# A change to a kernel

A Trainium2 kernel in raw Bass. Each change is traced through the code before it is run; then its result is given, and at the end why.

## The reference

~~~python
import numpy as np
import jax
import jax.numpy as jnp
def _softmax(x, axis=-1):
    return jax.nn.softmax(x, axis=axis)
def _gelu(x):
    return jax.nn.gelu(x, approximate=True)
def _silu(x):
    return jax.nn.silu(x)
def _sigmoid(x):
    return jax.nn.sigmoid(x)
def _layernorm(x, axis=-1, eps=1e-05):
    m = jnp.mean(x, axis=axis, keepdims=True)
    v = jnp.var(x, axis=axis, keepdims=True)
    return (x - m) / jnp.sqrt(v + eps)
def _scatter_add(tgt, idx, src, axis=0):
    return tgt.at[idx].add(src)
def _segment_sum(src, seg, n):
    return jax.ops.segment_sum(src, seg, n)
kernel_name = 'mk_xattn_ffn_d1_seqx_r4_d5590e'
def setup_inputs(seed: int=0):
    np.random.seed(seed)
    _w = jnp.asarray
    def _rec_inputs():
        import jax
        import jax.numpy as jnp
        _rk = jax.random.key(seed)
        x = -0.000125 + 0.9999 * jax.random.normal(jax.random.fold_in(_rk, 1), (4, 1024, 256), jnp.float32)
        _lenS = 1024 - jax.random.randint(jax.random.fold_in(_rk, 7), (4,), 0, max(1, 1024 // 4) + 1, jnp.int32)
        _lenS2 = 77 - jax.random.randint(jax.random.fold_in(_rk, 8), (4,), 0, max(1, 77 // 4) + 1, jnp.int32)
        _ctx_768P = jax.random.normal(jax.random.fold_in(_rk, 11), (4, 16, 192), jnp.float32)
        _ctx_768c = jax.random.dirichlet(jax.random.fold_in(_rk, 511), 0.3 * jnp.ones((16,), jnp.float32), (4, 77))
        _ctx_768t = jnp.einsum('bsk,bkd->bsd', _ctx_768c, _ctx_768P)
        _ctx_768t = _ctx_768t * jax.lax.rsqrt(jnp.mean(jnp.square(_ctx_768t)) + 1e-12) * 0.953939
        ctx_768 = 0.00272024 + 0.999456 * (_ctx_768t + 0.3 * jax.random.normal(jax.random.fold_in(_rk, 611), (4, 77, 192), jnp.float32))
        return (x, ctx_768)
    x, ctx_768 = _rec_inputs()
    def _L0_xattn_setup():
        import jax, jax.numpy as jnp
        import numpy as np
        QUERY_DIM = 256
        CONTEXT_DIM = 192
        HEADS = 8
        DIM_HEAD = 64
        INNER = HEADS * DIM_HEAD
        key = jax.random.key(seed)
        ks = jax.random.split(key, 7)
        B, S, L = (8, 1024, 77)
        x = jax.random.normal(ks[0], (B, S, QUERY_DIM), dtype=jnp.float32)
        context = jax.random.normal(ks[1], (B, L, CONTEXT_DIM), dtype=jnp.float32)
        Wq = jax.random.normal(ks[2], (QUERY_DIM, INNER), dtype=jnp.float32) * QUERY_DIM ** (-0.5)
        Wk = jax.random.normal(ks[3], (CONTEXT_DIM, INNER), dtype=jnp.float32) * CONTEXT_DIM ** (-0.5)
        Wv = jax.random.normal(ks[4], (CONTEXT_DIM, INNER), dtype=jnp.float32) * CONTEXT_DIM ** (-0.5)
        Wo = jax.random.normal(ks[5], (INNER, QUERY_DIM), dtype=jnp.float32) * INNER ** (-0.5)
        bo = jax.random.normal(ks[6], (QUERY_DIM,), dtype=jnp.float32) * 0.01
        return {'x': x, 'context': context, 'Wq': Wq, 'Wk': Wk, 'Wv': Wv, 'Wo': Wo, 'bo': bo}
    _L0_xattn_all = _L0_xattn_setup()
    _L0_xattn_in = {k: v for k, v in _L0_xattn_all.items() if k in ('Wq', 'Wk', 'Wv', 'Wo', 'bo')}
    del _L0_xattn_all
    def _L0_ffn_setup():
        import jax, jax.numpy as jnp
        import numpy as np
        NUM_EXPERTS = 8
        TOP_K = 2
        key = jax.random.key(seed)
        ks = jax.random.split(key, 5)
        B, L, E, H, N = (2, 512, 256, 512, NUM_EXPERTS)
        return {'x': jax.random.normal(ks[0], (B, L, E), dtype=jnp.float32), 'gate_kernel': jax.random.normal(ks[1], (E, N), dtype=jnp.float32) / np.sqrt(E), 'w0_kernel': jax.random.normal(ks[2], (N, E, H), dtype=jnp.float32) / np.sqrt(E), 'w1_kernel': jax.random.normal(ks[3], (N, E, H), dtype=jnp.float32) / np.sqrt(E), 'wo_kernel': jax.random.normal(ks[4], (N, H, E), dtype=jnp.float32) / np.sqrt(H)}
    _L0_ffn_all = _L0_ffn_setup()
    _L0_ffn_in = {k: v for k, v in _L0_ffn_all.items() if k in ('gate_kernel', 'w0_kernel', 'w1_kernel', 'wo_kernel')}
    del _L0_ffn_all
    return {'x': x, 'ctx_768': ctx_768, 'L0_xattn_Wq': _L0_xattn_in['Wq'], 'L0_xattn_Wk': _L0_xattn_in['Wk'], 'L0_xattn_Wv': _L0_xattn_in['Wv'], 'L0_xattn_Wo': _L0_xattn_in['Wo'], 'L0_xattn_bo': _L0_xattn_in['bo'], 'L0_ffn_gate_kernel': _L0_ffn_in['gate_kernel'], 'L0_ffn_w0_kernel': _L0_ffn_in['w0_kernel'], 'L0_ffn_w1_kernel': _L0_ffn_in['w1_kernel'], 'L0_ffn_wo_kernel': _L0_ffn_in['wo_kernel']}
def reference(x, ctx_768, L0_xattn_Wq, L0_xattn_Wk, L0_xattn_Wv, L0_xattn_Wo, L0_xattn_bo, L0_ffn_gate_kernel, L0_ffn_w0_kernel, L0_ffn_w1_kernel, L0_ffn_wo_kernel):
    import jax
    import jax.numpy as jnp
    def _L0_xattn_ref(x, context, Wq, Wk, Wv, Wo, bo):
        import jax, jax.numpy as jnp
        import numpy as np
        QUERY_DIM = 256
        CONTEXT_DIM = 192
        HEADS = 8
        DIM_HEAD = 64
        INNER = HEADS * DIM_HEAD
        B, S, _ = x.shape
        L = context.shape[1]
        scale = DIM_HEAD ** (-0.5)
        q = (x @ Wq).reshape(B, S, HEADS, DIM_HEAD).transpose(0, 2, 1, 3)
        k = (context @ Wk).reshape(B, L, HEADS, DIM_HEAD).transpose(0, 2, 1, 3)
        v = (context @ Wv).reshape(B, L, HEADS, DIM_HEAD).transpose(0, 2, 1, 3)
        attn = jnp.einsum('bhsd,bhld->bhsl', q, k) * scale
        attn = jax.nn.softmax(attn, axis=-1)
        out = jnp.einsum('bhsl,bhld->bhsd', attn, v)
        out = out.transpose(0, 2, 1, 3).reshape(B, S, INNER)
        return out @ Wo + bo
    def _L0_ffn_ref(x, gate_kernel, w0_kernel, w1_kernel, wo_kernel):
        import jax, jax.numpy as jnp
        import numpy as np
        NUM_EXPERTS = 8
        TOP_K = 2
        B, L, E = x.shape
        gate_logits = jnp.einsum('ble,en->bln', x, gate_kernel)
        top_k_weights, top_k_indices = jax.lax.top_k(gate_logits, TOP_K)
        softmax_probs = jax.nn.softmax(top_k_weights.astype(jnp.float32), axis=-1)
        weights = jnp.zeros_like(gate_logits)
        b_idx = jnp.arange(B)[:, None, None]
        l_idx = jnp.arange(L)[:, None]
        weights = weights.at[b_idx, l_idx, top_k_indices].set(softmax_probs)
        layer_w0 = jnp.einsum('ble,neh->blnh', x, w0_kernel)
        layer_w1 = jnp.einsum('ble,neh->blnh', x, w1_kernel)
        layer_mult = jax.nn.silu(layer_w0) * layer_w1
        intermediate = jnp.einsum('blnh,nhe->blne', layer_mult, wo_kernel)
        output = jnp.einsum('blne,bln->ble', intermediate, weights)
        return output
    x = x + _L0_xattn_ref(_layernorm(x, axis=-1), ctx_768, L0_xattn_Wq, L0_xattn_Wk, L0_xattn_Wv, L0_xattn_Wo, L0_xattn_bo)
    x = x + _L0_ffn_ref(_layernorm(x, axis=-1), L0_ffn_gate_kernel, L0_ffn_w0_kernel, L0_ffn_w1_kernel, L0_ffn_wo_kernel)
    return x
_drawn_inputs = setup_inputs
def setup_inputs(seed=0):
    import zlib
    import numpy as np
    out = dict(_drawn_inputs(seed))
    spreads = {}
    factors = {}
    for name, (base, spread) in spreads.items():
        noise = np.random.default_rng([zlib.crc32(name.encode()), seed]).standard_normal(out[name].shape)
        drawn = base * np.exp(spread * noise) if base else spread * noise
        out[name] = jnp.asarray(drawn.astype(out[name].dtype))
    for name, factor in factors.items():
        out[name] = (out[name] * factor).astype(out[name].dtype)
    return out
~~~

## The kernel

This version passes the check below. Parts that the changes do not touch are left out, as marked.

~~~python
from contextlib import ExitStack
import concourse.bass as bass
from concourse import mybir
P = 128
def xattn_moe(nc, x_in, ctx_in, wq_in, wk_in, wv_in, wo_in, bo_in, gate_in, w0_in, w1_in, w2_in, out):
    f32, f16 = mybir.dt.float32, mybir.dt.float16
    i32, u32 = mybir.dt.int32, mybir.dt.uint32
    ALU, ACT, AX = mybir.AluOpType, mybir.ActivationFunctionType, mybir.AxisListType
    NB, S, D = x_in.shape
    L, C = ctx_in.shape[1:]
    INNER = wq_in.shape[1]
    DH = 64
    H = INNER // DH
    E, _, F = w0_in.shape
    TOPK = 2
    T = NB * S
    NT = T // P
    NW = NT // 2
    TPB = S // P
    KD = D // P
    KF = F // P
    NP = H // 2
    HL = H * L
    HALF = HL // 2
    KL = -(-HL // P)
    LAST = HL - (KL - 1) * P
    PAIR = 2 * L
    CR = C - P
    REGION = T + P
    NF = TOPK * NT + E - 1
# ... lines 31 to 38 stand in the diff
    SA = 16.0
# ... lines 40 to 46 stand in the diff
            return stack.enter_context(nc.sbuf_tensor(name, shape, dt))
        def sem(name):
            return stack.enter_context(nc.semaphore(name))
# ... lines 50 to 56 stand in the diff
        region = sb("region", [P, E])
        iota_j = sb("iota_j", [1, NF])
        token = sb("token", [P, NT])
        gate = sb("gate", [P, KD, E])
        a_hi = sb("a_hi", [P, NB, KD, HL], f16)
        a_lo = sb("a_lo", [P, NB, KD, HL], f16)
        b_hi = sb("b_hi", [P, NB, KL, D], f16)
        b_lo = sb("b_lo", [P, NB, KL, D], f16)
        x = sb("x", [P, NT, D])
# ... lines 66 to 71 left out
        xT_hi = sb("xT_hi", [P, 2, D], f16)
        xT_lo = sb("xT_lo", [P, 2, D], f16)
# ... lines 74 to 78 left out
        pT_hi = sb("pT_hi", [P, 2, KL * P], f16)
        pT_lo = sb("pT_lo", [P, 2, KL * P], f16)
        stats2 = sb("stats2", [P, 2, 6])
        mv2 = sb("mv2", [P, 2, 2, 2])
        ve2 = sb("ve2", [P, 2, 2])
        ln2 = sb("ln2", [P, 2, 2])
# ... lines 85 to 91 stand in the diff
        arg8 = sb("arg8", [P, 2, 2, 8], u32)
        chosen = sb("chosen", [P, 2, 2, TOPK, E])
        mask = sb("mask", [P, 2, 2, E], f16)
        seen = sb("seen", [P, 2, 2, E], f16)
        row_of = sb("row_of", [P, 2, 2, E])
        row_ch = sb("row_ch", [P, 2, 2, TOPK, E])
        row_at = sb("row_at", [P, 2, 2, TOPK], u32)
# ... lines 99 to 101 left out
        share = sb("share", [P, 2, 2, TOPK])
        share_ch = sb("share_ch", [P, 2, 2, TOPK, E])
# ... lines 104 to 109 left out
        tab_e = sb("tab_e", [1, NF], i32)
        tab_row = sb("tab_row", [1, NF], i32)
# ... lines 112 to 134 left out
        bo = early("hi", [1, D])
        pad_i = early("hi", [P, 1]).bitcast(i32)
        token_i = early("hi", [P, NT]).bitcast(i32)
        iota_j_i = early("hi", [1, NF]).bitcast(i32)
        wq = early("lo", [P, KD, INNER])
        wqT = early("lo", [P, NP, D])
        wk = early("lo", [P, 2, INNER])
        wv = early("lo", [P, 2, INNER])
        wo = early("lo", [P, NP, D])
# ... lines 144 to 165 stand in the diff
        pr_ready pT_ready phi_ready plo_ready y_ready x1_ready x1_stored st_ready mv_ready ve_ready ln2_ready
        r2_ready nt_chain xn2_ready x2T_ready x2T_copied gate_ready logit_ready max8_ready
# ... lines 168 to 180 stand in the diff
                eng.wait_ge(semaphore, n)
        def one(tile, i):
# ... lines 183 to 189 stand in the diff
                def pair(o):
                    w = (i - o) // 2
                    return (w, w % 2) if (i - o) % 2 == 0 and 0 <= w < NW else None
# ... lines 193 to 199 left out
                    def pair(o, q=q):
                        h = (q - o) // 2
                        return (ii * 2 + h, h % 2) if (q - o) % 2 == 0 else None
# ... lines 203 to 226 left out
        def _(sp):
# ... lines 228 to 232 left out
            sp.dma_start(wv[0:CR, 1, :], wv_in[P:C, :]).then_inc(s["wv_loaded"], 16)
            xs = x_in.rearrange("b s d -> (b s) d").rearrange("(t p) d -> p t d", p=P)
            for n in range(4):
                if n == 1:
                    sp.dma_start(wo[:, :, :], wo_in.rearrange("(k p) n -> p k n", p=P)).then_inc(s["wo_loaded"], 16)
                    sp.dma_start(gate[:, :, :], gate_in.rearrange("(k p) n -> p k n", p=P)).then_inc(s["small_loaded"], 16)
                    sp.dma_start(bo[:, :], bo_in.rearrange("(a n) -> a n", a=1)).then_inc(s["small_loaded"], 16)
                sp.dma_start(x[:, n * TX:(n + 1) * TX, :], xs[:, n * TX:(n + 1) * TX, :]).then_inc(x_loaded[n], 16)
            w_src = [w0_in.rearrange("e (k p) f -> e p k f", p=P), w1_in.rearrange("e (k p) f -> e p k f", p=P),
                     w2_in.rearrange("e (k p) f -> e p k f", p=P)]
            w_dst = [stage[:, m * KD * F:(m + 1) * KD * F].rearrange("p (k f) -> p k f", k=k) for m, k in enumerate((KD, KD, KF))]
            for m in range(3):
                sp.dma_start(w_dst[m], w_src[m][0]).then_inc(w_loaded[m], 16)
# ... lines 246 to 252 stand in the diff
                    sp.wait_ge(s["x1_ready"], t + 1)
                    sp.dma_start(out[bass.ds(t * P, P), :], one(x, t)).then_inc(s["x1_stored"], 16)
                if part(-1) and part(-1)[1] > 0 and (part(3) or not isinstance(i, int)):
                    ex, quarter = part(-1)
                    m = quarter - 1
                    sp.wait_ge(s["w_lo_ready"], ex * 4 + (m + 2))
                    sp.dma_start(w_dst[m], w_src[m][bass.ds(ex + 1, 1)].rearrange("e p k f -> (e p) k f")).then_inc(w_loaded[m], 16)
            attend(sp, body)
            sp.wait_ge(s["table_ready"], 1)
            for n in range(E // 2):
                r = sp.value_load(tab_pad[0:1, n:n + 1], min_val=0, max_val=SPARE - P)
                sp.dma_start(xg[bass.ds(r, P), :], pad[:, :]).then_inc(s["pad_filled"], 16)
            sp.wait_ge(s["pad_filled"], 16 * E)
# ... lines 266 to 279 stand in the diff
        @block.gpsimd
        def _(pool):
            nc.gpsimd.memset(ident[:, :], 0.0)
# ... lines 283 to 285 left out
            nc.gpsimd.memset(pad[:, :], 0.0)
            nc.gpsimd.memset(rows[:, :, :, :], 0.0)
# ... lines 288 to 290 left out
            nc.gpsimd.iota(iota_j_i[:, :], pattern=[[1, NF]], base=0, channel_multiplier=0)
            nc.gpsimd.iota(token_i[:, :], pattern=[[P, NT]], base=0, channel_multiplier=1)
            nc.gpsimd.iota(pad_i[:, :], pattern=[[0, 1]], base=T, channel_multiplier=1).then_inc(s["consts_ready"], 1)
            pool.wait_ge(s["consts_ready"], 1)
            nc.gpsimd.affine_select(out=ident[:, :], in_=ident[:, :], compare_op=ALU.not_equal, fill=1.0, base=0,
                                    pattern=[[-1, P]], channel_multiplier=1).then_inc(s["consts_ready"], 1)
# ... lines 297 to 299 left out
            nc.gpsimd.tensor_copy(iota_e[:, :], iota_e_i[:, :])
# ... lines 301 to 309 stand in the diff
                    rows[:, wp, tile, :], None).then_inc(scattered[wp], 16)
            def body(i, q, live, pair, part):
                if live(-1):
                    t, sl = i - 1, (q + 1) % 2
                    pool.wait_ge(s["rtot_ready"], t + 1)
                    nc.gpsimd.tensor_tensor(
                        prob[:, sl, :].rearrange("p (h l) -> p h l", h=H), prob[:, sl, :].rearrange("p (h l) -> p h l", h=H),
# ... lines 317 to 322 stand in the diff
                    scatter(wp, 0, 0)
# ... lines 324 to 326 left out
                if pair(8):
# ... lines 328 to 330 left out
                    nc.gpsimd.tensor_tensor(diff[:, wp, :], max8[:, wp, :, 1:2].rearrange("p t a -> p (t a)"),
                                            max8[:, wp, :, 0:1].rearrange("p t a -> p (t a)"), ALU.subtract).then_inc(s["diff_ready"], 1)
                    pool.wait_ge(s["mask_ready"], w + 1)
                    need(pool, s["seen_ready"], w)
                    nc.gpsimd.tensor_tensor(seen[:, wp, 1, :], seen[:, wp, 0, :], mask[:, wp, 0, :], ALU.add).then_inc(s["seen_mid"], 1)
# ... lines 336 to 344 stand in the diff
                    pool.wait_ge(s["share_ready"], w + 1)
                    nc.gpsimd.tensor_tensor(share[:, wp, :, 1:2].rearrange("p t k -> p (t k)"), expd[:, wp, :],
                                            share[:, wp, :, 0:1].rearrange("p t k -> p (t k)"), ALU.mult).then_inc(s["share_chain"], 1)
                    pool.wait_ge(s["share_chain"], w * 2 + 1)
# ... lines 349 to 376 stand in the diff
                        yo[:, sl, :], None, compute_op=ALU.add).then_inc(added[sl], 16)
            experts(pool, fbody)
        @block.scalar
        def _(act):
            nc.scalar.preload_act_table_set("natural_log_exp_and_others")
            for n, (what, m, k) in enumerate(jobs):
                act.wait_ge(s["setup_done_pe"], n + 1)
                bank = ps[:, n % 8, :]
                if what == "ctxT":
                    rows_n = P if m == 0 else CR
                    nc.scalar.activation(ctxT[0:rows_n, m, :], bank[0:rows_n, 0:NB * L], ACT.Copy).then_inc(s["setup_copied"], 1)
                elif what == "wqT":
                    nc.scalar.activation(wqT[:, 2 * m:2 * m + 2, :].rearrange("p a d -> p (a d)"), bank[:, :], ACT.Copy).then_inc(s["setup_copied"], 1)
# ... lines 390 to 408 left out
            def body(i, q, live, pair, part):
# ... lines 410 to 413 left out
                if live(0):
# ... lines 415 to 418 left out
                    for h in range(H):
                        b, at = h // (H // 2), h % (H // 2) * L
                        last = nc.scalar.activation(prob[:, sl, h * L:(h + 1) * L], ps[:, BS + b, at:at + L], ACT.Exp,
# ... lines 422 to 430 left out
                if live(2):
# ... lines 432 to 434 left out
                    nc.scalar.activation(xT_hi[:, sl, :], ps[:, BX, 0:D], ACT.Copy).then_inc(s["xhi_ready"], 1)
                if live(3):
                    t, sl = i + 3, (q + 1) % 2
                    need(act, s["xT_ready"], t - 1)
                    nc.scalar.activation(xn[:, sl, :], one(x, t), ACT.Identity, bias=nmr1[:, bass.ds(t, 1)],
                                         scale=rstd1[:, bass.ds(t, 1)]).then_inc(s["xn_ready"], 1)
                if part(0):
                    ex = part(0)[0]
                    for m in {0: (0,), 1: (0, 1), 2: (1, 2), 3: (2,)}[q]:
                        act.wait_ge(w_loaded[m], ex * 16 + 16)
                    nc.scalar.activation(one(w_hi, ex * 4 + q), stage[:, q * WPART:(q + 1) * WPART], ACT.Copy, scale=SW).then_inc(s["w_hi_ready"], 1)
                if pair(6):
                    w, wp = pair(6)
# ... lines 448 to 453 stand in the diff
                    nc.scalar.activation(ln2[:, wp, :], ve2[:, wp, :], ACT.Ln).then_inc(s["ln2_ready"], 1)
                    act.wait_ge(s["ln2_ready"], w + 1)
                    nc.scalar.activation(r2[:, wp, :], ln2[:, wp, :], ACT.Exp, scale=-0.5).then_inc(s["r2_ready"], 1)
# ... lines 457 to 459 left out
            for n in range(E // 2, E):
# ... lines 461 to 487 stand in the diff
            v = nc.vector
            def low(n):
                what, m, k = jobs[n]
                dve.wait_ge(s["setup_hi"], n - COPIES + 1)
                bank = ps[:, n % 8, :]
                if what == "A":
                    v.scalar_tensor_tensor(a_lo[:, :, k, m * L:(m + 1) * L], bank[:, 0:NB * L].rearrange("p (b l) -> p b l", b=NB), SA,
                                           a_hi[:, :, k, m * L:(m + 1) * L], ALU.mult, ALU.subtract).then_inc(s["setup_lo"], 1)
                else:
                    v.scalar_tensor_tensor(b_lo[:, m, k, :], bank[:, 0:D], SA, b_hi[:, m, k, :], ALU.mult, ALU.subtract).then_inc(s["setup_lo"], 1)
# ... lines 498 to 538 left out
            def body(i, q, live, pair, part):
# ... lines 540 to 544 left out
                if pair(8):
# ... lines 546 to 548 left out
                    for n in range(2):
                        last = v.tensor_tensor(chosen[:, wp, n, :, :], iota_e[:, :].unsqueeze(1).to_broadcast([P, TOPK, E]),
# ... lines 551 to 572 left out
                if live(-3):
                    t = i - 3
                    dve.wait_ge(s["y_ready"], t + 1)
                    v.scalar_tensor_tensor(one(x, t), ps[:, BY, 0:D], 1.0 / (SA * SP_), one(x, t), ALU.mult, ALU.add).then_inc(s["x1_ready"], 1)
                if live(1):
                    t, sl = i + 1, (q + 1) % 2
                    dve.wait_ge(s["xhi_ready"], t + 1)
                    v.tensor_tensor(xT_lo[:, sl, :], ps[:, BX, 0:D], xT_hi[:, sl, :], ALU.subtract).then_inc(s["xlo_ready"], 1)
                if live(-3):
                    t, sl = i - 3, (q + 1) % 2
                    dve.wait_ge(s["x1_ready"], t + 1)
                    dve.sem_inc(s["issued_dve"], 1)
                    v.bn_stats(stats2[:, sl, :], one(x, t)).then_inc(s["st_ready"], 1)
# ... lines 586 to 594 stand in the diff
                    ex, quarter = part(-1)
                    dve.wait_ge(s["w_hi_ready"], ex * 4 + (quarter + 1))
                    v.scalar_tensor_tensor(one(w_lo, ex * 4 + quarter), stage[:, quarter * WPART:(quarter + 1) * WPART], SW,
                                           one(w_hi, ex * 4 + quarter), ALU.mult, ALU.subtract).then_inc(s["w_lo_ready"], 1)
                if pair(8):
                    w, wp = pair(8)
                    dve.wait_ge(s["rank_ready"], w + 1)
                    v.tensor_tensor(row_of[:, wp, :, :], ps[:, BG, 2 * E:4 * E].rearrange("p (n e) -> p n e", n=2),
# ... lines 603 to 671 left out
            link3(v.tensor_tensor(past[:, :, :], iota_j[:, :].unsqueeze(2).to_broadcast([1, NF, E]),
                                  ends[:, :].unsqueeze(1).to_broadcast([1, NF, E]), ALU.is_ge))
            link3(v.tensor_reduce(eid[:, :], past[:, :, :], AX.X, ALU.add))
            link3(v.tensor_tensor(past[:, :, :], iota_e[0:1, :].unsqueeze(1).to_broadcast([1, NF, E]),
                                  eid[:, :].unsqueeze(2).to_broadcast([1, NF, E]), ALU.is_equal))
            link3(v.tensor_tensor(past[:, :, :], past[:, :, :], off[:, :].unsqueeze(1).to_broadcast([1, NF, E]), ALU.mult))
            link3(v.tensor_reduce(rowj[:, :], past[:, :, :], AX.X, ALU.add))
            link3(v.tensor_scalar(spare[:, :], eid[:, :], float(E), float(SPARE - SURE * P), ALU.is_equal, ALU.mult))
            link3(v.tensor_tensor(rowj[:, :], rowj[:, :], spare[:, :], ALU.add))
            link3(v.scalar_tensor_tensor(tab_row[:, :], iota_j[:, :], float(P), rowj[:, :], ALU.mult, ALU.add))
# ... lines 682 to 701 stand in the diff
            mm, tr = nc.tensor.matmul, nc.tensor.transpose
            pe.wait_ge(s["consts_ready"], 2)
            made = {}
            for n, (what, m, k) in enumerate(jobs):
                if what not in made:
# ... lines 707 to 710 left out
                    if what == "B":
                        pe.wait_ge(s["small_loaded"], 32)
                        pe.wait_ge(s["consts_ready"], 3)
# ... lines 714 to 720 left out
                bank = ps[:, n % 8, :]
                if what == "ctxT":
                    w = P if m == 0 else CR
                    for b in range(NB):
                        last = tr(bank[0:w, b * L:(b + 1) * L], ctx[:, b, m * P:m * P + w], ident[0:L, 0:L])
                elif what == "wqT":
                    for g in range(512 // P):
                        hp, kd = 2 * m + g // KD, g % KD
                        last = tr(bank[:, g * P:(g + 1) * P], wq[:, kd, hp * P:(hp + 1) * P], ident[:, :])
                elif what in ("kT", "vT"):
                    w = wk if what == "kT" else wv
                    mm(bank[:, 0:NB * L], w[:, 0, m * P:(m + 1) * P], ctxT[:, 0, :], start=True, stop=False)
                    last = mm(bank[:, 0:NB * L], w[0:CR, 1, m * P:(m + 1) * P], ctxT[0:CR, 1, :], start=False, stop=True)
                elif what == "A":
                    lo = m % 2 * DH
                    last = mm(bank[:, 0:NB * L], wqT[lo:lo + DH, m // 2, k * P:(k + 1) * P], kT[lo:lo + DH, m // 2, :], start=True, stop=True)
                else:
# ... lines 738 to 740 left out
                    for p in pairs:
                        c0 = P + k * P - p * PAIR
                        last = mm(bank[:, 0:D], vT[:, p, m, c0:c0 + P], wo[:, p, :], start=(p == pairs[0] and k > 0), stop=(p == pairs[-1]))
# ... lines 744 to 750 left out
            def body(i, q, live, pair, part):
                if live(0):
# ... lines 753 to 755 left out
                    for half in range(2):
                        need(pe, s[("e_half", "e_ready")[half]], t)
                        cols = slice(half * HALF, (half + 1) * HALF)
                        for k in range(KD):
                            ks = slice(k * P, (k + 1) * P)
                            last = split_product(
# ... lines 762 to 772 left out
                if pair(7):
# ... lines 774 to 776 left out
                    for n in range(2):
                        for k in range(KD):
                            last = mm(ps[:, BG, n * E:(n + 1) * E], x2T[:, n, k * P:(k + 1) * P], gate[:, k, :], start=(k == 0), stop=(k == KD - 1))
                    last.then_inc(s["gate_ready"], 1)
                if live(-2):
# ... lines 782 to 785 left out
                    for c in range(KL):
                        w = P if c < KL - 1 else LAST
                        cs = slice(c * P, (c + 1) * P)
                        last = split_product(
# ... lines 790 to 801 left out
                if live(2):
                    t, sl = i + 2, q % 2
                    pe.wait_ge(s["xn_ready"], t + 1)
                    need(pe, s["xlo_ready"], t)
                    for k in range(KD):
                        last = tr(ps[:, BX, k * P:(k + 1) * P], xn[:, sl, k * P:(k + 1) * P], ident[:, :])
                    last.then_inc(s["xT_ready"], 1)
                if pair(6):
                    w, wp = pair(6)
                    pe.wait_ge(s["xn2_ready"], w + 1)
# ... lines 812 to 818 stand in the diff
            pe.wait_ge(s["seen_ready"], NW)
            mm(ps[:, BG, 0:E], ones[:, :], seen[:, NW % 2, 0, :], start=True, stop=True).then_inc(s["cnt_ready"], 1)
            pe.wait_ge(s["table_ready"], 1)
# ... lines 822 to 863 stand in the diff
_INS = ["x", "ctx_768", "L0_xattn_Wq", "L0_xattn_Wk", "L0_xattn_Wv", "L0_xattn_Wo", "L0_xattn_bo",
        "L0_ffn_gate_kernel", "L0_ffn_w0_kernel", "L0_ffn_w1_kernel", "L0_ffn_wo_kernel"]
# ... lines 866 to 880 left out
~~~

## The check

Each version is built for the chip and then run in the instruction-level simulator with its race detector on. The run must end, and the outputs must be finite and agree with the reference within bounds. A version can fail by a data race, a semaphore race, a deadlock, NaN or inf, wrong values, a read of memory that it has not written, or a refusal by the build. The simulator fills memory that was never written with NaN and refuses most reads of bytes that still belong to an earlier tile.

## Change 1, to the kernel above

~~~diff
--- before.py
+++ after.py
@@ -31,8 +31,8 @@
     SURE = TOPK * NT
     SPARE = E * REGION
     ROWS = SPARE + (NF - SURE) * P
-    TOKEN = D + E
-    ROW = D + 2 * E
+    NOTE = 2 * E
+    ROW = 2 * D + 2 * NOTE
     WPART = (KD * F * 2 + KF * D) // 4
     EPS = 1e-5
     SCALE = DH ** -0.5
@@ -40,7 +40,7 @@
     SP_ = 256.0
     SW = 64.0
     SH = 4.0
-    xg = nc.dram_tensor("expert_rows", [ROWS, ROW], f32, kind="Internal").ap()
+    xg = nc.dram_tensor("expert_rows", [ROWS, ROW], f16, kind="Internal").ap()
     stack = ExitStack()
     with stack:
         def sb(name, shape, dt=f32):
@@ -50,7 +50,7 @@
         ident = sb("ident", [P, P])
         before = sb("before", [P, P], f16)
         ones = sb("ones", [P, P], f16)
-        pad = sb("pad", [P, ROW])
+        pad = sb("pad", [P, ROW], f16)
         iota_e_i = sb("iota_e_i", [P, E], i32)
         iota_e = sb("iota_e", [P, E])
         region_i = sb("region_i", [P, E], i32)
@@ -85,7 +85,8 @@
         r2 = sb("r2", [P, 2, 2])
         nt2 = sb("nt2", [P, 2, 2])
         rstd2 = sb("rstd2", [P, 2, 2])
-        rows = sb("rows", [P, 2, 2, ROW])
+        xn2 = sb("xn2", [P, 2, D])
+        rows = sb("rows", [P, 2, 2, ROW], f16)
         x2T = sb("x2T", [P, 2, D])
         logit = sb("logit", [P, 2, 2, E])
         max8 = sb("max8", [P, 2, 2, 8])
@@ -144,22 +145,20 @@
         PADDED = P + PAIR + P
         vT = early("lo", [P, NP, NB, PADDED])
         stage = sb("stage", [P, WE])
-        gT_hi = xT_hi
-        gT_lo = xT_lo
-        hT_hi = pT_hi
-        hT_lo = pT_lo
-        xin = stage[:, 0:2 * ROW].rearrange("p (s d) -> p s d", s=2)
-        silu = stage[:, 2 * ROW:2 * ROW + F]
-        hid = stage[:, 2 * ROW + F:2 * ROW + 3 * F].rearrange("p (s f) -> p s f", s=2)
-        yo = stage[:, 2 * ROW + 3 * F:2 * ROW + 3 * F + 2 * D].rearrange("p (s d) -> p s d", s=2)
+        silu = stage[:, 0:F]
+        hid = stage[:, F:3 * F].rearrange("p (s f) -> p s f", s=2)
+        yo = stage[:, 3 * F:3 * F + 2 * D].rearrange("p (s d) -> p s d", s=2)
+        halves = stage[:, 3 * F + 2 * D:5 * F + 2 * D].bitcast(f16).rearrange("p (s n) -> p s n", s=2)
+        gT = a_hi[:, 0:2, :, :].rearrange("p b k n -> p (b k n)")[:, 0:4 * D].rearrange("p (s c n) -> p s c n", s=2, n=P)
+        hT = a_hi[:, 2:4, :, :].rearrange("p b k n -> p (b k n)")[:, 0:4 * F].rearrange("p (s c n) -> p s c n", s=2, n=P)
+        notes = a_lo[:, :, :, :].rearrange("p b k n -> p (b k n)")[:, 0:NF * 2 * NOTE]
+        note = notes.bitcast(f32)
         past = prob[0:1, 0, 0:NF * E].rearrange("p (j e) -> p j e", e=E)
         eid, rowj, spare = (prob[0:1, 1, n * NF:(n + 1) * NF] for n in range(3))
-        weight = sb("weight", [P, NF])
-        row_token = sb("row_token", [P, NF])
         target = sb("target", [P, 2, 1], u32)
         ps = stack.enter_context(nc.psum_tensor("ps", [P, 8, 512], f32))
         BX, BS, BP, BY, BT, BG = 0, 1, 3, 5, 6, 7
-        FA, FB, FX, FH, FO = 1, 2, 0, 3, 5
+        FA, FB, FO = 0, 2, 4
         names = """consts_ready ctx_loaded wk_loaded wq_loaded wv_loaded wo_loaded small_loaded vT_zeroed
         setup_done_pe setup_copied setup_hi setup_lo ln1_stats ln1_chain ln1_ve ln1_r0 ln1_act ln1_ready
         xn_ready xT_ready xhi_ready xlo_ready scores_ready max_ready bias_ready e_half e_ready rtot_ready
@@ -168,13 +167,14 @@
         arg8_ready chosen_ready mask_ready seen_mid seen_ready diff_ready expd_ready rank_ready row_chain rows_ready
         one_e_ready share_ready share_chain payload_ready w_hi_ready w_lo_ready
         issued_pool issued_dve cnt_ready table_chain table_ready pad_filled spare_filled
-        fxT_ready fhi_ready flo_ready up_a_ready up_b_ready silu_ready hid_ready hT_ready hhi_ready
-        hlo_ready down_ready yo_ready meta_ready target_ready""".split()
+        up_a_ready up_b_ready silu_ready hid_ready hhi_ready
+        hlo_ready down_ready yo_ready target_ready xn2_hi rows_filled""".split()
         s = {n: sem(n) for n in names}
         x_loaded = [sem(f"x_loaded{n}") for n in range(4)]
         w_loaded = [sem(f"w_loaded{n}") for n in range(3)]
         scattered = [sem(f"scattered{n}") for n in range(2)]
         xin_loaded = [sem(f"xin_loaded{n}") for n in range(2)]
+        hT_loaded = [sem(f"hT_loaded{n}") for n in range(2)]
         added = [sem(f"added{n}") for n in range(2)]
         def need(eng, semaphore, n):
             if not isinstance(n, int) or n > 0:
@@ -183,7 +183,7 @@
             return tile[:, bass.ds(i, 1), :].rearrange("p a n -> p (a n)")
         A_FIRST, A_LAST = -3, 2 * (NW - 1) + 9
         A_LOOP = (12, NT - 4)
-        F_FIRST, F_LAST = -1, NF + 1
+        F_FIRST, F_LAST = 0, NF + 1
         F_LOOP = (2, 2 + (NF - 4) // 2 * 2)
         def attend(eng, body):
             def straight(i):
@@ -246,7 +246,7 @@
             sp.wait_ge(s["consts_ready"], 3)
             for n in range(NF - SURE):
                 sp.dma_start(xg[SPARE + n * P:SPARE + (n + 1) * P, :], pad[:, :]).then_inc(s["spare_filled"], 16)
-            sp.dma_start(out[T:T + P, :], pad[:, 0:D]).then_inc(s["spare_filled"], 16)
+            sp.dma_start(out[T:T + P, :], pad[:, 0:2 * D].bitcast(f32)).then_inc(s["spare_filled"], 16)
             def body(i, q, live, pair, part):
                 if live(-3):
                     t = i - 3
@@ -266,14 +266,21 @@
             sp.wait_ge(s["spare_filled"], 16 * (NF - SURE + 1))
             for n in range(2):
                 sp.wait_ge(scattered[n], 16 * 2 * TOPK * NW // 2)
+            def load(t, sl):
+                r = sp.value_load(tab_row[0:1, bass.ds(t, 1)], min_val=0, max_val=ROWS - P)
+                sp.dma_start_transpose(gT[:, sl, :, :], xg[bass.ds(r, P), 0:2 * D]).then_inc(xin_loaded[sl], 16)
+                sp.dma_start(notes[:, bass.ds(t * (2 * NOTE), 2 * NOTE)], xg[bass.ds(r, P), 2 * D:ROW]).then_inc(xin_loaded[sl], 16)
             def fbody(i, q, live):
                 if live(2):
-                    t, sl = i + 2, q
-                    r = sp.value_load(tab_row[0:1, bass.ds(t, 1)], min_val=0, max_val=ROWS - P)
-                    need(sp, s["fxT_ready"], t - 1)
-                    need(sp, s["meta_ready"], t - 1)
-                    sp.dma_start(xin[:, sl, :], xg[bass.ds(r, P), :]).then_inc(xin_loaded[sl], 16)
-            fbody(-2, 0, lambda c: c == 2)
+                    sp.wait_ge(s["up_b_ready"], i + 1)
+                    load(i + 2, q)
+                if live(0):
+                    t, sl = i, q
+                    sp.wait_ge(s["hlo_ready"], t + 1)
+                    need(sp, s["down_ready"], t - 1)
+                    sp.dma_start_transpose(hT[:, sl, :, :], halves[:, sl, :]).then_inc(hT_loaded[sl], 16)
+            for t in range(2):
+                load(t, t)
             experts(sp, fbody)
             for n in range(2):
                 sp.wait_ge(added[n], 16 * ((NF + 1 - n) // 2))
@@ -301,9 +308,11 @@
             nc.gpsimd.tensor_copy(region[:, :], region_i[:, :])
             nc.gpsimd.tensor_copy(iota_j[:, :], iota_j_i[:, :])
             nc.gpsimd.tensor_copy(token[:, :], token_i[:, :])
-            nc.gpsimd.tensor_copy(pad[:, TOKEN:TOKEN + 1], pad_i[:, :]).then_inc(s["consts_ready"], 1)
+            nc.gpsimd.tensor_copy(pad[:, 2 * D:ROW].bitcast(f32)[:, E:E + 1], pad_i[:, :]).then_inc(s["consts_ready"], 1)
             nc.gpsimd.memset(vT[:, :, :, :], 0.0).then_inc(s["vT_zeroed"], 1)
             pool.wait_ge(s["consts_ready"], 3)
+            def rows_note(wp):
+                return rows[:, wp, :, 2 * D:ROW].bitcast(f32)
             def scatter(wp, tile, k):
                 nc.gpsimd.indirect_dma_start(
                     xg[:, :], bass.IndirectOffsetOnAxis(ap=row_at[:, wp, tile, k:k + 1], axis=0),
@@ -317,6 +326,7 @@
                         rtot[:, sl, :].unsqueeze(2).to_broadcast([P, H, L]), ALU.mult).then_inc(s["pr_ready"], 1)
                 if pair(9):
                     w, wp = pair(9)
+                    pool.wait_ge(s["rows_filled"], w + 1)
                     pool.wait_ge(s["payload_ready"], w + 1)
                     pool.wait_ge(s["rows_ready"], w + 1)
                     pool.sem_inc(s["issued_pool"], 1)
@@ -336,9 +346,9 @@
                     pool.wait_ge(s["seen_mid"], w + 1)
                     need(pool, s["rank_ready"], w)
                     nc.gpsimd.tensor_tensor(seen[:, 1 - wp, 0, :], seen[:, wp, 1, :], mask[:, wp, 1, :], ALU.add).then_inc(s["seen_ready"], 1)
-                    pool.wait_ge(s["xn2_ready"], w + 1)
-                    pool.sem_inc(s["issued_pool"], 1)
-                    nc.gpsimd.tensor_copy(rows[:, wp, :, TOKEN:TOKEN + 1].rearrange("p t a -> p (t a)"), token[:, bass.ds(w * 2, 2)])
+                    pool.wait_ge(s["xn2_hi"], w + 1)
+                    nc.gpsimd.tensor_tensor(rows[:, wp, :, D:2 * D], xn2[:, :, :], rows[:, wp, :, 0:D], ALU.subtract).then_inc(s["rows_filled"], 1)
+                    nc.gpsimd.tensor_copy(rows_note(wp)[:, :, E:E + 1].rearrange("p t a -> p (t a)"), token[:, bass.ds(w * 2, 2)])
                 if pair(8):
                     w, wp = pair(8)
                     pool.wait_ge(s["expd_ready"], w + 1)
@@ -349,28 +359,22 @@
                     nc.gpsimd.tensor_tensor(share_ch[:, wp, :, :, :], chosen[:, wp, :, :, :],
                                             share[:, wp, :, :].unsqueeze(3).to_broadcast([P, 2, TOPK, E]), ALU.mult).then_inc(s["share_chain"], 1)
                     pool.wait_ge(s["share_chain"], w * 2 + 2)
-                    nc.gpsimd.tensor_tensor(rows[:, wp, :, D:D + E], share_ch[:, wp, :, 0, :], share_ch[:, wp, :, 1, :],
+                    nc.gpsimd.tensor_tensor(rows_note(wp)[:, :, 0:E], share_ch[:, wp, :, 0, :], share_ch[:, wp, :, 1, :],
                                             ALU.add).then_inc(s["payload_ready"], 1)
             attend(pool, body)
             pool.wait_ge(s["table_ready"], 1)
             pool.wait_ge(s["x1_stored"], 16 * NT)
             pool.wait_ge(s["spare_filled"], 16 * (NF - SURE + 1))
             def fbody(i, q, live):
-                if live(1):
-                    t, sl = i + 1, 1 - q
-                    ex = pool.value_load(tab_e[0:1, bass.ds(t, 1)], min_val=0, max_val=E - 1)
-                    pool.wait_ge(xin_loaded[sl], t * 8 + (16 - 8 * sl))
-                    pool.sem_inc(s["issued_pool"], 1)
-                    nc.gpsimd.tensor_copy(weight[:, bass.ds(t, 1)], xin[:, sl, bass.ds(ex + D, 1)])
-                    nc.gpsimd.tensor_copy(row_token[:, bass.ds(t, 1)], xin[:, sl, TOKEN:TOKEN + 1]).then_inc(s["meta_ready"], 1)
                 if live(-2):
                     t, sl = i - 2, q
-                    need(pool, added[1 - sl], t * 8 + 8 * sl)
-                    pool.wait_ge(s["meta_ready"], t + 1)
+                    pool.wait_ge(s["up_b_ready"], t + 1)
+                    need(pool, added[sl], (t - sl) * 8)
                     pool.sem_inc(s["issued_pool"], 1)
-                    nc.gpsimd.tensor_copy(target[:, sl, :], row_token[:, bass.ds(t, 1)]).then_inc(s["target_ready"], 1)
+                    nc.gpsimd.tensor_copy(target[:, sl, :], note[:, bass.ds(t * NOTE + E, 1)]).then_inc(s["target_ready"], 1)
                     pool.wait_ge(s["target_ready"], t + 1)
                     pool.wait_ge(s["yo_ready"], t + 1)
+                    need(pool, added[1 - sl], t * 8 + 8 * sl)
                     pool.sem_inc(s["issued_pool"], 1)
                     nc.gpsimd.indirect_dma_start(
                         out[:, :], bass.IndirectOffsetOnAxis(ap=target[:, sl, :], axis=0),
@@ -448,6 +452,11 @@
                     act.wait_ge(s["x2T_ready"], w + 1)
                     need(act, s["gate_ready"], w)
                     nc.scalar.activation(x2T[:, :, :].rearrange("p n d -> p (n d)"), ps[:, BT, :], ACT.Copy).then_inc(s["x2T_copied"], 1)
+                if pair(7):
+                    w, wp = pair(7)
+                    act.wait_ge(s["xn2_ready"], w + 1)
+                    need(act, scattered[wp], (w - wp) * (8 * 2 * TOPK))
+                    nc.scalar.activation(rows[:, wp, :, 0:D], xn2[:, :, :], ACT.Copy).then_inc(s["xn2_hi"], 1)
                 if pair(4):
                     w, wp = pair(4)
                     act.wait_ge(s["ve_ready"], w + 1)
@@ -461,27 +470,20 @@
                 r = act.value_load(tab_pad[0:1, n:n + 1], min_val=0, max_val=SPARE - P)
                 act.dma_start(xg[bass.ds(r, P), :], pad[:, :]).then_inc(s["pad_filled"], 16)
             def fbody(i, q, live):
-                if live(-1):
-                    t, sl = i - 1, 1 - q
-                    act.wait_ge(s["hT_ready"], t + 1)
-                    need(act, s["down_ready"], t - 1)
-                    nc.scalar.activation(hT_hi[:, sl, 0:F], ps[:, FH, :], ACT.Copy).then_inc(s["hhi_ready"], 1)
                 if live(0):
-                    t = i
+                    t, sl = i, q
                     act.wait_ge(s["up_a_ready"], t + 1)
                     need(act, s["hid_ready"], t)
-                    nc.scalar.activation(silu, ps[:, FA, :], ACT.Silu, scale=1.0 / SW).then_inc(s["silu_ready"], 1)
-                if live(1):
-                    t, sl = i + 1, 1 - q
-                    act.wait_ge(s["fxT_ready"], t + 1)
-                    need(act, s["up_b_ready"], t - 1)
-                    nc.scalar.activation(gT_hi[:, sl, :], ps[:, FX, 0:D], ACT.Copy).then_inc(s["fhi_ready"], 1)
-                if live(-1):
-                    t, sl = i - 1, 1 - q
+                    nc.scalar.activation(silu, ps[:, FA + sl, :], ACT.Silu, scale=1.0 / SW).then_inc(s["silu_ready"], 1)
+                    act.wait_ge(s["hid_ready"], t + 1)
+                    need(act, hT_loaded[sl], (t - sl) * 8)
+                    nc.scalar.activation(halves[:, sl, 0:F], hid[:, sl, :], ACT.Copy).then_inc(s["hhi_ready"], 1)
+                if live(-2):
+                    t, sl = i - 2, q
+                    ex = act.value_load(tab_e[0:1, bass.ds(t, 1)], min_val=0, max_val=E - 1)
                     act.wait_ge(s["down_ready"], t + 1)
-                    act.wait_ge(s["meta_ready"], t + 1)
                     need(act, added[sl], (t - sl) * 8)
-                    nc.scalar.activation(yo[:, sl, :], ps[:, FO, 0:D], ACT.Copy, scale=weight[:, bass.ds(t, 1)]).then_inc(s["yo_ready"], 1)
+                    nc.scalar.activation(yo[:, sl, :], ps[:, FO + sl, 0:D], ACT.Copy, scale=note[:, bass.ds(t * NOTE + ex, 1)]).then_inc(s["yo_ready"], 1)
             experts(act, fbody)
         @block.vector
         def _(dve):
@@ -586,9 +588,10 @@
                 if pair(6):
                     w, wp = pair(6)
                     dve.wait_ge(s["nt_chain"], w * 3 + 3)
-                    need(dve, scattered[wp], (w - wp) * (8 * 2 * TOPK))
+                    need(dve, s["rows_filled"], w)
+                    need(dve, s["x2T_ready"], w)
                     for n in range(2):
-                        last = v.tensor_scalar(rows[:, wp, n, 0:D], one(x, w * 2 + n), mv2[:, wp, n, 0:1], rstd2[:, wp, n:n + 1],
+                        last = v.tensor_scalar(xn2[:, n, :], one(x, w * 2 + n), mv2[:, wp, n, 0:1], rstd2[:, wp, n:n + 1],
                                                ALU.subtract, ALU.mult)
                     last.then_inc(s["xn2_ready"], 1)
                 if part(-1):
@@ -682,20 +685,13 @@
             link3(v.tensor_scalar(tab_e[:, :], eid[:, :], float(E - 1), None, ALU.min))
             v.tensor_tensor(tab_pad[:, :], cnt[:, :], region[0:1, :], ALU.add).then_inc(s["table_ready"], 1)
             def fbody(i, q, live):
-                if live(-1):
-                    t, sl = i - 1, 1 - q
-                    dve.wait_ge(s["hhi_ready"], t + 1)
-                    v.tensor_tensor(hT_lo[:, sl, 0:F], ps[:, FH, :], hT_hi[:, sl, 0:F], ALU.subtract).then_inc(s["hlo_ready"], 1)
                 if live(0):
                     t, sl = i, q
                     dve.wait_ge(s["up_b_ready"], t + 1)
                     dve.wait_ge(s["silu_ready"], t + 1)
-                    need(dve, s["hT_ready"], t - 1)
-                    v.scalar_tensor_tensor(hid[:, sl, :], ps[:, FB, :], SH / SW, silu, ALU.mult, ALU.mult).then_inc(s["hid_ready"], 1)
-                if live(1):
-                    t, sl = i + 1, 1 - q
-                    dve.wait_ge(s["fhi_ready"], t + 1)
-                    v.tensor_tensor(gT_lo[:, sl, :], ps[:, FX, 0:D], gT_hi[:, sl, :], ALU.subtract).then_inc(s["flo_ready"], 1)
+                    v.scalar_tensor_tensor(hid[:, sl, :], ps[:, FB + sl, :], SH / SW, silu, ALU.mult, ALU.mult).then_inc(s["hid_ready"], 1)
+                    dve.wait_ge(s["hhi_ready"], t + 1)
+                    v.tensor_tensor(halves[:, sl, F:2 * F], hid[:, sl, :], halves[:, sl, 0:F], ALU.subtract).then_inc(s["hlo_ready"], 1)
             experts(dve, fbody)
         @block.tensor
         def _(pe):
@@ -812,7 +808,7 @@
                     need(pe, s["x2T_copied"], w)
                     for n in range(2):
                         for k in range(KD):
-                            last = tr(ps[:, BT, (n * KD + k) * P:(n * KD + k + 1) * P], rows[:, wp, n, k * P:(k + 1) * P], ident[:, :])
+                            last = tr(ps[:, BT, (n * KD + k) * P:(n * KD + k + 1) * P], xn2[:, n, k * P:(k + 1) * P], ident[:, :])
                     last.then_inc(s["x2T_ready"], 1)
             attend(pe, body)
             pe.wait_ge(s["row_chain"], NW * 2)
@@ -822,42 +818,26 @@
             pe.wait_ge(s["w_lo_ready"], 4 * E)
             half = (w_hi, w_lo)
             def fbody(i, q, live):
-                if live(-1):
-                    t, sl = i - 1, 1 - q
-                    pe.wait_ge(s["hid_ready"], t + 1)
-                    need(pe, s["hlo_ready"], t)
-                    for c in range(KF):
-                        last = tr(ps[:, FH, c * P:(c + 1) * P], hid[:, sl, c * P:(c + 1) * P], ident[:, :])
-                    last.then_inc(s["hT_ready"], 1)
                 if live(0):
                     t, sl = i, q
                     ex = pe.value_load(tab_e[0:1, bass.ds(t, 1)], min_val=0, max_val=E - 1)
-                    pe.wait_ge(s["flo_ready"], t + 1)
-                    need(pe, s["silu_ready"], t)
-                    need(pe, s["hid_ready"], t)
+                    pe.wait_ge(xin_loaded[sl], t * 16 + (32 - 16 * sl))
+                    need(pe, s["silu_ready"], t - 1)
+                    need(pe, s["hid_ready"], t - 1)
                     for m, (bank, ready) in enumerate(((FA, "up_a_ready"), (FB, "up_b_ready"))):
                         for k in range(KD):
-                            ks = slice(k * P, (k + 1) * P)
                             last = split_product(
-                                ps[:, bank, :], gT_hi[:, sl, ks], gT_lo[:, sl, ks],
+                                ps[:, bank + sl, :], gT[:, sl, k, :], gT[:, sl, KD + k, :],
                                 *(weights(tile, ex, (m * KD + k) * F, F) for tile in half), k == 0, k == KD - 1)
                         last.then_inc(s[ready], 1)
-                if live(1):
-                    t, sl = i + 1, 1 - q
-                    pe.wait_ge(xin_loaded[sl], t * 8 + (16 - 8 * sl))
-                    need(pe, s["flo_ready"], t)
-                    for k in range(KD):
-                        last = tr(ps[:, FX, k * P:(k + 1) * P], xin[:, sl, k * P:(k + 1) * P], ident[:, :])
-                    last.then_inc(s["fxT_ready"], 1)
-                if live(-1):
-                    t, sl = i - 1, 1 - q
+                if live(-2):
+                    t, sl = i - 2, q
                     ex = pe.value_load(tab_e[0:1, bass.ds(t, 1)], min_val=0, max_val=E - 1)
-                    pe.wait_ge(s["hlo_ready"], t + 1)
-                    need(pe, s["yo_ready"], t)
+                    pe.wait_ge(hT_loaded[sl], t * 8 + (16 - 8 * sl))
+                    need(pe, s["yo_ready"], t - 1)
                     for c in range(KF):
-                        cs = slice(c * P, (c + 1) * P)
                         last = split_product(
-                            ps[:, FO, 0:D], hT_hi[:, sl, cs], hT_lo[:, sl, cs],
+                            ps[:, FO + sl, 0:D], hT[:, sl, c, :], hT[:, sl, KF + c, :],
                             *(weights(tile, ex, 2 * KD * F + c * D, D) for tile in half), c == 0, c == KF - 1)
                     last.then_inc(s["down_ready"], 1)
             experts(pe, fbody)
~~~

### Trace

1. Diff in order.
   - `NOTE` = 2E = 16 and `ROW` = 2·256+32 = 544 fp16. `xg`, `pad` and `rows` become f16, and `xn2` is new.
   - `gT`, `hT` and `notes` alias `a_hi`/`a_lo`; `halves` lies in `stage`. `weight`, `row_token` and `xin` go.
   - Banks become FA 0/1, FB 2/3, FO 4/5. New semaphores are `xn2_hi`, `rows_filled` and `hT_loaded`; `F_FIRST` is 0.
   - SP: `pad` bitcast for `out`, two DMAs per `load`, and an SBUF transpose of `halves`.
   - Pool: note bytes, low half of `rows`, new target waits. ACT: high half of `rows`, `halves` high part, new `yo` scale.
   - DVE: `xn2`, low part of `halves`. PE: transposes removed, products read `gT`/`hT`.

2. Sizes: NT=32, NF=64+7=71, HL=616.
   - `stage` must hold WE columns, which must be at least 3072 because `w_dst` covers three parts of 1024. `halves` ends at 5·512+2·256 = 3072 and holds 1024 fp32 = 2048 fp16, so two slots of 1024 = 2F.
   - `a_hi[:, 0:2]` has 2·2·616 = 2464 elements. `gT` takes 1024 (2×4×128) and `hT` takes 2048 (2×8×128) of the other half.
   - `notes` takes 71·32 = 2272 of 4928. All fit.
   - A note is 32 fp16 = 16 fp32: weights in 0..7, token in 8. `t * NOTE + E` in the fp32 view matches `t * (2 * NOTE)` in the f16 view.

3. Alias lifetime: can a load overwrite `a_hi` while scores still read it? SP waits `table_ready`, which DVE raises only after `cnt_ready`, and PE issues that count matmul after its whole `attend`. The last score matmul is therefore finished, since matmuls complete in program order by the Trainium skill's TensorE page. `a_lo` follows the same chain.

4. `xn2` has one slot. DVE at window w waits `rows_filled` ≥ w and `x2T_ready` ≥ w.
   - For w=1, Pool has finished its subtract of window 0, after waiting for `xn2_hi` ≥ 1, and PE has transposed window 0. All three readers are closed.
   - For w=15 the counts are 15 and 15, in the same relation.

5. Does that wait close a cycle?
   - DVE writes window w+1 at i=2w+8. Pool's subtract of window w is also at 2w+8, after `diff`, `mask_ready` ≥ w+1 and `rank_ready` ≥ w.
   - `rank_ready` ≥ w concerns window w-1, handled at 2w+6. DVE's first `pair(8)` block, where `chosen` is made, precedes the `xn2` block, while the final rank addition after it is not needed for this window.
   - ACT raises `xn2_hi` at 2w+7. The exact line for `mask_ready` is left out, and so is that for `rtot_ready`, so their place cannot be quoted. No printed line makes a cycle.

6. `rows` reuse: ACT waits `scattered[wp]` ≥ (w-wp)·32. For w=2 that is 64, four scatters of 16. Pool's low half and token copy follow `xn2_hi`, so they inherit it.
   - `rows_filled` is raised before the token copy. Can a scatter read an old token? The scatter also waits `payload_ready`, raised by a later Pool instruction; each Q7 core handles its own partitions in order and that completion needs all eight cores. The token is in place.

7. Pad and `out`: `pad` is zeroed over 544 fp16 and its token is at fp32 column 8 of the note. `pad[:, 0:2 * D].bitcast(f32)` is [128,256], equal to an `out` row block. Waiting for `consts_ready` ≥ 3 covers both. Unused note columns of `rows` are memset, so the note load reads no unwritten bytes from a scattered row.

8. `xin_loaded` takes 32 per tile. PE's `t*16+(32-16*sl)` gives t=0: 32, t=1: 32, t=2: 64, t=3: 64, t=70: 1152 = 36·32.
   - Could the two DMAs sharing the semaphore satisfy a wait early? The threshold is the full total of both. The next load on that slot is issued after `up_b_ready` ≥ i+1, which follows PE's wait. The warning about two DMAs in flight on one semaphore is met.

9. `hT_loaded`: PE's `t*8+(16-8*sl)` gives 16, 16, 32. SP at tile t waits `down_ready` ≥ t-1, so the product of t-2 has read that slot. ACT waits `(t-sl)*8` (t=2: 16, t=3: 16) before rewriting `halves`, so the transpose of t-2 has finished reading. DVE writes the low part only after `hhi_ready` ≥ t+1, inheriting that wait.

10. `silu` has one slot: ACT waits `hid_ready` ≥ t. DVE rewrites `hid[:, sl]` for t after ACT's copy of t-1 was awaited, hence that of t-2 too. DVE's own read of `hid` is behind ACT, which waited `hid_ready` ≥ t+1, so the same-engine read is covered.

11. PSUM: PE writes FA/FB slots for t after `silu_ready` and `hid_ready` ≥ t-1, which frees tile t-2. FO needs `yo_ready` ≥ t-1. At t=70 each is 69, freeing tile 68. Adjacent tiles use different banks, and attention's readers precede `table_ready`.

12. Deadlock in the experts part: at i=t, PE runs product t and then down t-2, which needs SP's transpose issued at i=t-2. SP at i loads i+2 after `up_b_ready`, then waits `hlo_ready` ≥ i+1, supplied by ACT and DVE at the same i. ACT reaches `yo` of t-2 after its tile t work, and PE's product t does not need it. The loop 2..67 loads at most tile 69; the straight tail loads 70 and ends with down 70 at i=72.

13. Pool: `target[sl]` waits for `added[sl]` ≥ (t-sl)·8, the scatter of t-2. `added[1-sl]` ≥ t·8+8·sl gives 16 at t=1 and 16 at t=2, so the accumulating DMAs stay serial. Notes are visible through `up_b_ready` for Pool and `down_ready` for ACT. ACT's `yo` waits for `added[sl]` too.

14. Transposes: fp16 data, 128 rows, SBUF destination, issued only from SP, so one descriptor stream. The skill's DMA page allows those. Slot offsets are 1024 and 2048 bytes, with `hT` at 4928 = 154·32; the base of `a_hi` rests on the allocator. Out [128,4,128] from [128,512] and [128,8,128] from [128,1024] match `gT[:, sl, k, :]` and the KD/KF offsets of the low parts, assuming chunked output order.

15. Space: `rows` and `pad` keep their bytes (4352 and 1088); `xn2` adds 2048 and 568 go, a growth of 1480 bytes. The total cannot be formed, since several declarations are left out.

16. Weighing: no fault is established. The riskiest new access is the transpose of `halves` into `hT`, closed by SP's `hlo_ready`/`down_ready` waits and PE's full `hT_loaded` count. What stays open is a builder refusal over alignment or space, and the unseen placement of the attention waits. The forecast is a pass.

Verdict before the run: it passes the check (chance of passing: 76 in 100).

### Result

The version produced NaN or inf.

~~~text
NonfiniteError: rows has 11 nan elements, 0.01579733455882353%
~~~

## Why change 1 failed

Another version passed the same check. Against the failing version (the hunks that bear on the fault; 2 others are left out):

~~~diff
--- before.py
+++ after.py
@@ -32,7 +32,7 @@
     SPARE = E * REGION
     ROWS = SPARE + (NF - SURE) * P
     NOTE = 2 * E
-    ROW = 2 * D + 2 * NOTE
+    ROW = D + NOTE
     WPART = (KD * F * 2 + KF * D) // 4
     EPS = 1e-5
     SCALE = DH ** -0.5
@@ -40,7 +40,7 @@
     SP_ = 256.0
     SW = 64.0
     SH = 4.0
-    xg = nc.dram_tensor("expert_rows", [ROWS, ROW], f16, kind="Internal").ap()
+    xg = nc.dram_tensor("expert_rows", [ROWS, ROW], f32, kind="Internal").ap()
     stack = ExitStack()
     with stack:
         def sb(name, shape, dt=f32):
@@ -86,7 +86,7 @@
         nt2 = sb("nt2", [P, 2, 2])
         rstd2 = sb("rstd2", [P, 2, 2])
         xn2 = sb("xn2", [P, 2, D])
-        rows = sb("rows", [P, 2, 2, ROW], f16)
+        rows = sb("rows", [P, 2, 2, ROW])
         x2T = sb("x2T", [P, 2, D])
         logit = sb("logit", [P, 2, 2, E])
         max8 = sb("max8", [P, 2, 2, 8])
@@ -151,8 +151,7 @@
         halves = stage[:, 3 * F + 2 * D:5 * F + 2 * D].bitcast(f16).rearrange("p (s n) -> p s n", s=2)
         gT = a_hi[:, 0:2, :, :].rearrange("p b k n -> p (b k n)")[:, 0:4 * D].rearrange("p (s c n) -> p s c n", s=2, n=P)
         hT = a_hi[:, 2:4, :, :].rearrange("p b k n -> p (b k n)")[:, 0:4 * F].rearrange("p (s c n) -> p s c n", s=2, n=P)
-        notes = a_lo[:, :, :, :].rearrange("p b k n -> p (b k n)")[:, 0:NF * 2 * NOTE]
-        note = notes.bitcast(f32)
+        note = a_lo[:, :, :, :].rearrange("p b k n -> p (b k n)")[:, 0:NF * 2 * NOTE].bitcast(f32)
         past = prob[0:1, 0, 0:NF * E].rearrange("p (j e) -> p j e", e=E)
         eid, rowj, spare = (prob[0:1, 1, n * NF:(n + 1) * NF] for n in range(3))
         target = sb("target", [P, 2, 1], u32)
@@ -168,7 +167,7 @@
         one_e_ready share_ready share_chain payload_ready w_hi_ready w_lo_ready
         issued_pool issued_dve cnt_ready table_chain table_ready pad_filled spare_filled
         up_a_ready up_b_ready silu_ready hid_ready hhi_ready
-        hlo_ready down_ready yo_ready target_ready xn2_hi rows_filled""".split()
+        hlo_ready down_ready yo_ready target_ready xn2_hi rows_filled issued_sp""".split()
         s = {n: sem(n) for n in names}
         x_loaded = [sem(f"x_loaded{n}") for n in range(4)]
         w_loaded = [sem(f"w_loaded{n}") for n in range(3)]
@@ -179,12 +178,14 @@
         def need(eng, semaphore, n):
             if not isinstance(n, int) or n > 0:
                 eng.wait_ge(semaphore, n)
+        def parts(wp):
+            return rows[:, wp, :, 0:D].bitcast(f16)
         def one(tile, i):
             return tile[:, bass.ds(i, 1), :].rearrange("p a n -> p (a n)")
         A_FIRST, A_LAST = -3, 2 * (NW - 1) + 9
         A_LOOP = (12, NT - 4)
         F_FIRST, F_LAST = 0, NF + 1
-        F_LOOP = (2, 2 + (NF - 4) // 2 * 2)
+        F_LOOP = (4, 4 + (NF - 6) // 2 * 2)
         def attend(eng, body):
             def straight(i):
                 def pair(o):
@@ -268,16 +269,19 @@
                 sp.wait_ge(scattered[n], 16 * 2 * TOPK * NW // 2)
             def load(t, sl):
                 r = sp.value_load(tab_row[0:1, bass.ds(t, 1)], min_val=0, max_val=ROWS - P)
-                sp.dma_start_transpose(gT[:, sl, :, :], xg[bass.ds(r, P), 0:2 * D]).then_inc(xin_loaded[sl], 16)
-                sp.dma_start(notes[:, bass.ds(t * (2 * NOTE), 2 * NOTE)], xg[bass.ds(r, P), 2 * D:ROW]).then_inc(xin_loaded[sl], 16)
+                sp.dma_start_transpose(gT[:, sl, :, :], xg[bass.ds(r, P), 0:D].bitcast(f16)).then_inc(xin_loaded[sl], 16)
+                sp.dma_start(note[:, bass.ds(t * NOTE, NOTE)], xg[bass.ds(r, P), D:ROW]).then_inc(xin_loaded[sl], 16)
             def fbody(i, q, live):
                 if live(2):
                     sp.wait_ge(s["up_b_ready"], i + 1)
+                    sp.sem_inc(s["issued_sp"], 1)
                     load(i + 2, q)
                 if live(0):
                     t, sl = i, q
                     sp.wait_ge(s["hlo_ready"], t + 1)
+                    sp.sem_inc(s["issued_sp"], 1)
                     need(sp, s["down_ready"], t - 1)
+                    sp.sem_inc(s["issued_sp"], 1)
                     sp.dma_start_transpose(hT[:, sl, :, :], halves[:, sl, :]).then_inc(hT_loaded[sl], 16)
             for t in range(2):
                 load(t, t)
@@ -308,11 +312,9 @@
             nc.gpsimd.tensor_copy(region[:, :], region_i[:, :])
             nc.gpsimd.tensor_copy(iota_j[:, :], iota_j_i[:, :])
             nc.gpsimd.tensor_copy(token[:, :], token_i[:, :])
-            nc.gpsimd.tensor_copy(pad[:, 2 * D:ROW].bitcast(f32)[:, E:E + 1], pad_i[:, :]).then_inc(s["consts_ready"], 1)
+            nc.gpsimd.tensor_copy(pad[:, D + E:D + E + 1], pad_i[:, :]).then_inc(s["consts_ready"], 1)
             nc.gpsimd.memset(vT[:, :, :, :], 0.0).then_inc(s["vT_zeroed"], 1)
             pool.wait_ge(s["consts_ready"], 3)
-            def rows_note(wp):
-                return rows[:, wp, :, 2 * D:ROW].bitcast(f32)
             def scatter(wp, tile, k):
                 nc.gpsimd.indirect_dma_start(
                     xg[:, :], bass.IndirectOffsetOnAxis(ap=row_at[:, wp, tile, k:k + 1], axis=0),
@@ -347,8 +349,8 @@
                     need(pool, s["rank_ready"], w)
                     nc.gpsimd.tensor_tensor(seen[:, 1 - wp, 0, :], seen[:, wp, 1, :], mask[:, wp, 1, :], ALU.add).then_inc(s["seen_ready"], 1)
                     pool.wait_ge(s["xn2_hi"], w + 1)
-                    nc.gpsimd.tensor_tensor(rows[:, wp, :, D:2 * D], xn2[:, :, :], rows[:, wp, :, 0:D], ALU.subtract).then_inc(s["rows_filled"], 1)
-                    nc.gpsimd.tensor_copy(rows_note(wp)[:, :, E:E + 1].rearrange("p t a -> p (t a)"), token[:, bass.ds(w * 2, 2)])
+                    nc.gpsimd.tensor_tensor(parts(wp)[:, :, D:2 * D], xn2[:, :, :], parts(wp)[:, :, 0:D], ALU.subtract).then_inc(s["rows_filled"], 1)
+                    nc.gpsimd.tensor_copy(rows[:, wp, :, D + E:D + E + 1].rearrange("p t a -> p (t a)"), token[:, bass.ds(w * 2, 2)])
                 if pair(8):
                     w, wp = pair(8)
                     pool.wait_ge(s["expd_ready"], w + 1)
@@ -359,7 +361,7 @@
                     nc.gpsimd.tensor_tensor(share_ch[:, wp, :, :, :], chosen[:, wp, :, :, :],
                                             share[:, wp, :, :].unsqueeze(3).to_broadcast([P, 2, TOPK, E]), ALU.mult).then_inc(s["share_chain"], 1)
                     pool.wait_ge(s["share_chain"], w * 2 + 2)
-                    nc.gpsimd.tensor_tensor(rows_note(wp)[:, :, 0:E], share_ch[:, wp, :, 0, :], share_ch[:, wp, :, 1, :],
+                    nc.gpsimd.tensor_tensor(rows[:, wp, :, D:D + E], share_ch[:, wp, :, 0, :], share_ch[:, wp, :, 1, :],
                                             ALU.add).then_inc(s["payload_ready"], 1)
             attend(pool, body)
             pool.wait_ge(s["table_ready"], 1)
@@ -456,7 +458,7 @@
                     w, wp = pair(7)
                     act.wait_ge(s["xn2_ready"], w + 1)
                     need(act, scattered[wp], (w - wp) * (8 * 2 * TOPK))
-                    nc.scalar.activation(rows[:, wp, :, 0:D], xn2[:, :, :], ACT.Copy).then_inc(s["xn2_hi"], 1)
+                    nc.scalar.activation(parts(wp)[:, :, 0:D], xn2[:, :, :], ACT.Copy).then_inc(s["xn2_hi"], 1)
                 if pair(4):
                     w, wp = pair(4)
                     act.wait_ge(s["ve_ready"], w + 1)
~~~

The message sizes `rows`: 11 / 0.0001579733 = 69632 = 128 × 544, exactly one scatter source `rows[:, wp, tile, :]` counted as f16. `rows` is declared f16, but its last 32 halfwords hold fp32 notes, written through `rows[:, wp, :, 2 * D:ROW].bitcast(f32)`. The indirect DMA in `scatter` passes the whole row under the f16 label. An fp32 softmax share has arbitrary low 16 bits, and a halfword whose bits 14 to 10 are all ones reads as f16 NaN or inf. With two shares per token, 256 low halves at about 1 in 32 give about 8, in line with 11. Upper halves of shares and the token values do not form that pattern. This is likely the exact set of elements; the message names only the tensor.

The repair declares `rows` and `xg` as f32 and writes the halves through `parts(wp)`. Shares are then scanned as fp32, and a pair of finite halves cannot have an all-ones fp32 exponent. The note load also becomes f32.

The bytes were right before, so the repair satisfies the finiteness check and cures no wrong data. By the Trainium skill's DMA page a cast needs differing dtypes and the default operation is memcpy. Source and destination were both f16, so on this point only the checker objects; a chip was not run.

The trace in hindsight. Step 2 computed the fp32 view of the note, and steps 6 and 7 asked only whether the bytes of `rows` were written and ordered. None asked under which dtype the scatter's `rows[:, wp, tile, :]` reads them. It was assumed that initialised bytes are finite under any label. The printed `rows = sb("rows", [P, 2, 2, ROW], f16)`, beside `rows_note(wp)[:, :, 0:E]` receiving fp32 shares, showed otherwise, as the check demands finiteness.

Step 11 is also incomplete. It tested t=70 but not the loop's first trip. With `F_LOOP` starting at 2, PE's `need(pe, s["yo_ready"], t - 1)` has t = 0 and a symbolic count, so `need` emits a wait for -1. The passing version starts at 4, where the count is 1. Whether -1 would have failed is not run. The passing version also adds `issued_sp` increments after SP's waits in `fbody`; nothing printed says whether the failing version would have needed them.

To carry over. When a change packs fp32 fields into a buffer declared f16, check the dtype under which each DMA reads the whole buffer, because a finiteness check can find NaN in the low halves of sound fp32 values. Choose the dtype of each view that is read, which is the declared one where the read takes no bitcast, so that every packed field it covers is finite under it.
